# A change to a kernel

A Trainium2 kernel in Tile for eight cores. Each change is traced through the code before it is run; then its result is given, and at the end why.

## The inputs

From the reference program:

~~~python
kernel_name = 'mk_conv_preact_d2_conv_nhwc96_b5f0bb'
~~~

The reference program's inputs, by name, type and shape, before any split over the cores:

~~~text
x: bfloat16 [64, 56, 56, 96]
L0_conv_w_qkv: bfloat16 [96, 288]
L0_conv_b_qkv: bfloat16 [288]
L0_conv_rel_pos: bfloat16 [3, 169]
L0_conv_w_out: bfloat16 [96, 96]
L0_conv_b_out: bfloat16 [96]
L1_conv_in_proj_w: bfloat16 [384, 96]
L1_conv_conv_w: bfloat16 [192, 1, 3, 3]
L1_conv_conv_b: bfloat16 [192]
L1_conv_x_proj_weight: bfloat16 [4, 38, 192]
L1_conv_dt_projs_weight: bfloat16 [4, 192, 6]
L1_conv_dt_projs_bias: bfloat16 [4, 192]
L1_conv_A_logs: bfloat16 [768, 16]
L1_conv_Ds: bfloat16 [768]
L1_conv_ln_gamma: bfloat16 [192]
L1_conv_ln_beta: bfloat16 [192]
L1_conv_out_proj_w: bfloat16 [96, 192]
~~~

## The kernel

This version passes the check below. Parts that the changes do not touch are left out, as marked.

~~~python
import numpy as np
import concourse.bass as bass
import concourse.tile as tile
from concourse import mybir
F16, F32, BF = mybir.dt.float16, mybir.dt.float32, mybir.dt.bfloat16
AL = mybir.AluOpType
AF = mybir.ActivationFunctionType
AX = mybir.AxisListType
PSUM = bass.MemoryType.PSUM
NB = 8
HW = 3136
# ... lines 12 to 30 stand in the diff
            if i // 3 == j // 3:
                grp[i, j] = 1.0 / 3.0
# ... lines 33 to 49 stand in the diff
    nc.sync.dma_start(out=g.id16[:], in_=t_id[:, :])
    idf = wp.tile([128, 128], F32, name="idf")
# ... lines 52 to 59 stand in the diff
    nc.sync.dma_start(out=g.cen[:].rearrange("p a b -> p (a b)"), in_=t_cen[:, :])
    g.onesb = wp.tile([96, 96], BF, name="onesb")
    nc.vector.memset(g.onesb[:], 1.0)
    g.zero = wp.tile([128, 1], F32, name="zero")
    nc.vector.memset(g.zero[:], 0.0)
    g.eps5 = wp.tile([128, 1], F32, name="eps5")
    nc.vector.memset(g.eps5[:], 1e-5)
    with tc.tile_pool(name="setup", bufs=1) as sp, tc.tile_pool(name="setup_ps", bufs=2, space=PSUM) as pp:
        def load(name, shape, src, dtype=None):
            b = sp.tile(shape, BF, name=name + "_b")
            nc.sync.dma_start(out=b[:], in_=src)
            if dtype is None:
                return b
            return b
        with nc.allow_non_contiguous_dma(reason="small weights"):
            wq = load("wqkv", [96, 288], ins["L0_conv_w_qkv"][:, :])
            g.wqkv = wp.tile([96, 288], F16, name="wqkv")
            nc.vector.tensor_copy(g.wqkv[:], wq[:])
            wo = load("wout", [96, 96], ins["L0_conv_w_out"][:, :])
            g.wout = wp.tile([96, 96], F16, name="wout")
            nc.vector.tensor_copy(g.wout[:], wo[:])
            bq = load("bqkv", [96, 3], ins["L0_conv_b_qkv"][:].rearrange("(s c) -> c s", s=3))
            g.bqkv = wp.tile([96, 3], F32, name="bqkv")
            nc.vector.tensor_copy(g.bqkv[:], bq[:])
            g.bqs = wp.tile([96, 1], F32, name="bqs")
            nc.vector.tensor_scalar_mul(g.bqs[:], g.bqkv[:, 0:1], float(32 ** -0.5))
            bv16 = sp.tile([96, 1], F16, name="bv16")
            nc.vector.tensor_copy(bv16[:], g.bqkv[:, 2:3])
            bo = load("bout", [96, 1], ins["L0_conv_b_out"][:].rearrange("(c o) -> c o", o=1))
            pb = pp.tile([96, 1], F32, name="pb", tag="pp")
            nc.tensor.matmul(pb[:], g.wout[:], bv16[:], start=True, stop=True)
            g.bout = wp.tile([96, 1], F32, name="bout")
            nc.vector.tensor_tensor(g.bout[:], pb[:], bo[:], AL.add)
            rb = sp.tile([128, 3, 49], BF, name="rb")
            nc.vector.memset(rb[:], 0.0)
            rp = ins["L0_conv_rel_pos"][:, :]
            for half in range(2):
                for i in range(7):
                    for gg in range(3):
                        src = _ap(rp, 13 * i + 169 * gg, [[1, 7], [13, 7], [1, 7]])
                        p0 = half * 64 + i * 7
                        nc.scalar.dma_start(out=rb[p0:p0 + 7, gg, :].rearrange("p (a b) -> p a b", a=7), in_=src)
            g.relb = wp.tile([128, 3, 8, 49], BF, name="relb")
            for w in range(8):
                nc.vector.tensor_copy(g.relb[:, :, w, :], rb[:, :, ::-1])
            inw = load("inw", [96, 4, 96], ins["L1_conv_in_proj_w"][:, :].rearrange("(q p) c -> p q c", p=96))
            inw16 = sp.tile([96, 4, 96], F16, name="inw16")
            nc.vector.tensor_copy(inw16[:], inw[:])
            cw = load("cw", [96, 2, 9], ins["L1_conv_conv_w"][:, :, :, :].rearrange("(h p) o a b -> p h (o a b)", h=2))
            cwf = sp.tile([96, 2, 9], F32, name="cwf")
            nc.vector.tensor_copy(cwf[:], cw[:])
            g.wtap = wp.tile([96, 2, 9, 96], F16, name="wtap")
            g.wz = wp.tile([96, 2, 96], F16, name="wz")
            for hf in range(2):
                for tap in range(9):
                    sc = sp.tile([96, 96], F16, name="sc", bufs=2)
                    nc.vector.tensor_scalar_mul(sc[:], inw16[:, hf, :], cwf[:, hf, tap:tap + 1])
                    pt = pp.tile([96, 96], F16, name="pt", tag="pp")
                    nc.tensor.transpose(pt[:], sc[:], g.id16[0:96, 0:96])
                    nc.vector.tensor_copy(g.wtap[:, hf, tap, :], pt[:])
                pt = pp.tile([96, 96], F16, name="pt", tag="pp")
                nc.tensor.transpose(pt[:], inw16[:, 2 + hf, :], g.id16[0:96, 0:96])
                nc.vector.tensor_copy(g.wz[:, hf, :], pt[:])
            cb = load("cb", [96, 2], ins["L1_conv_conv_b"][:].rearrange("(h p) -> p h", h=2))
            g.convb = wp.tile([96, 2], F32, name="convb")
            nc.vector.tensor_copy(g.convb[:], cb[:])
            xp = load("xp", [38, 4, 192], ins["L1_conv_x_proj_weight"][:, :, :].rearrange("k c d -> c k d"))
            xp16 = sp.tile([38, 4, 192], F16, name="xp16")
            nc.vector.tensor_copy(xp16[:], xp[:])
            xbc = load("xbc", [32, 4, 192], ins["L1_conv_x_proj_weight"][:, 6:38, :].rearrange("k c d -> c k d"))
            xbc16 = sp.tile([32, 4, 192], F16, name="xbc16")
            nc.vector.tensor_copy(xbc16[:], xbc[:])
# ... lines 132 to 162 stand in the diff
            g.dsel = wp.tile([96, 2, 96], F16, name="dsel")
            for hf in range(2):
                nc.vector.tensor_scalar_mul(g.dsel[:, hf, :], g.id16[0:96, 0:96], dsum[:, hf:hf + 1])
            lg = load("lg", [96, 2], ins["L1_conv_ln_gamma"][:].rearrange("(h p) -> p h", h=2))
            lb = load("lb", [96, 2], ins["L1_conv_ln_beta"][:].rearrange("(h p) -> p h", h=2))
            g.lng = wp.tile([96, 2], F32, name="lng")
            g.lnb = wp.tile([96, 2], F32, name="lnb")
            nc.vector.tensor_copy(g.lng[:], lg[:])
            nc.vector.tensor_copy(g.lnb[:], lb[:])
            ow = load("ow", [96, 192], ins["L1_conv_out_proj_w"][:, :])
            ow16 = sp.tile([96, 192], F16, name="ow16")
            nc.vector.tensor_copy(ow16[:], ow[:])
            g.wop = wp.tile([96, 2, 96], F16, name="wop")
            for hf in range(2):
                pt = pp.tile([96, 96], F16, name="pt", tag="pp")
                nc.tensor.transpose(pt[:], ow16[:, hf * 96:hf * 96 + 96], g.id16[0:96, 0:96])
                nc.vector.tensor_copy(g.wop[:, hf, :], pt[:])
def _gn_coeffs(nc, g, sp, pp, mv, n):
    m2 = sp.tile([96, n, 2], F32, name="gn_m2", bufs=2)
    nc.vector.tensor_tensor(m2[:, :, 1], mv[:, :, 0], mv[:, :, 0], AL.mult)
    nc.vector.tensor_tensor(m2[:, :, 1], m2[:, :, 1], mv[:, :, 1], AL.add)
    nc.vector.tensor_copy(m2[:, :, 0], mv[:, :, 0])
    ps = pp
    nc.tensor.matmul(ps[:, 0:2 * n], g.grp[:], m2[:].rearrange("p n t -> p (n t)"), start=True, stop=True)
    gm = sp.tile([96, n, 2], F32, name="gn_gm", bufs=2)
    nc.vector.tensor_copy(gm[:].rearrange("p n t -> p (n t)"), ps[:, 0:2 * n])
    var = sp.tile([96, n], F32, name="gn_var", bufs=2)
    nc.vector.tensor_tensor(var[:], gm[:, :, 0], gm[:, :, 0], AL.mult)
    nc.vector.tensor_tensor(var[:], gm[:, :, 1], var[:], AL.subtract)
    nc.vector.tensor_scalar_max(var[:], var[:], 0.0)
    nc.scalar.activation(var[:], var[:], AF.Ln, bias=g.eps5[0:96, :])
    scl = sp.tile([96, n], F32, name="gn_scl", bufs=2)
    nc.scalar.activation(scl[:], var[:], AF.Exp, scale=-0.5)
    sh = sp.tile([96, n], F32, name="gn_sh", bufs=2)
    nc.vector.tensor_tensor(sh[:], gm[:, :, 0], scl[:], AL.mult)
    nc.vector.tensor_scalar_mul(sh[:], sh[:], -1.0)
    return scl, sh
def _attention(tc, x, g):
    nc = tc.nc
    with (
        tc.tile_pool(name="at1", bufs=1) as p1,
        tc.tile_pool(name="at2", bufs=2) as p2,
        tc.tile_pool(name="at_ps", bufs=2, space=PSUM) as psA,
        tc.tile_pool(name="at_psS", bufs=1, space=PSUM) as psS,
        tc.tile_pool(name="at_psT", bufs=1, space=PSUM) as psT,
    ):
# ... lines 209 to 215 left out
        for pr in range(4):
            xt = xts[0]
            for im in range(2):
                b = pr * 2 + im
                for i in range(7):
                    src = x[b, i * 8:(i + 1) * 8, :, :].rearrange("h (j w) c -> j h (w c)", w=8)
                    p0 = im * 64 + i * 7
                    nc.sync.dma_start(out=xt[p0:p0 + 7, :, :, :].rearrange("p h w c -> p h (w c)"), in_=src)
            xT = p2.tile([96, 2, 8, 8, 49], BF, name="xT")
            for hh in range(8):
                pt = psA.tile([96, 8, 128], BF, name="pt", tag="A")
# ... lines 227 to 233 left out
            mv = p2.tile([96, 2, 2], F32, name="mv")
            for im in range(2):
                st = p2.tile([96, 8, 6], F32, name="st")
# ... lines 237 to 246 left out
            for hh in range(8):
# ... lines 248 to 252 left out
                nc.scalar.activation(q[:].rearrange("p i w n -> p i (w n)"), pq[:, :, 0:392], AF.Identity,
                                     bias=g.bqs[:], scale=float(32 ** -0.5))
# ... lines 255 to 258 left out
                nc.scalar.activation(k[:].rearrange("p i w n -> p i (w n)"), pk[:, :, 0:392], AF.Identity,
                                     bias=g.bqkv[:, 1:2])
                pv = psA.tile([128, 2, 512], F32, name="pv", tag="A")
# ... lines 262 to 309 left out
                for par in range(2):
                    dst = oo[:].rearrange("p i (w r) n -> p r i w n", r=2)[:, par]
# ... lines 312 to 315 left out
                po = psA.tile([96, 2, 512], F32, name="po", tag="A")
                for im in range(2):
                    nc.tensor.matmul(po[:, im, 0:392], g.wout[:], oo[:, im].rearrange("p w n -> p (w n)"), start=True, stop=True)
                for im in range(2):
                    b = pr * 2 + im
                    for i in range(7):
                        nc.vector.scalar_tensor_tensor(
                            x2v[:, i, hh, :, :, b].rearrange("p j w -> p w j"),
                            po[:, im, 0:392].rearrange("p (w i j) -> p w i j", w=8, i=7)[:, :, i, :], g.bout[:],
                            xT[:, im, hh, :, :].rearrange("p w (i j) -> p w i j", i=7)[:, :, i, :], AL.add, AL.add)
def _norm(tc, g):
    nc = tc.nc
    xp = g.xp
    with (
        tc.tile_pool(name="cv1", bufs=1) as p1,
        tc.tile_pool(name="cv2", bufs=2) as p2,
        tc.tile_pool(name="cv_pg", bufs=1, space=PSUM) as pgp,
    ):
# ... lines 334 to 336 left out
        nc.gpsimd.memset(xp[:, 1:57, 57, :], 0.0)
        mv = p1.tile([96, 8, 2], F32, name="mv2")
        for b in range(8):
            st = p2.tile([96, 7, 6], F32, name="st2")
            for j in range(7):
                nc.vector.bn_stats(st[:, j, :], g.x2[:, j * 448:(j + 1) * 448, b])
            nc.vector.bn_aggr(mv[:, b, :], st[:])
        pg = pgp.tile([96, 16], F32, name="pg2")
        scl, sh = _gn_coeffs(nc, g, p1, pg, mv, 8)
        x2r = g.x2[:].rearrange("p (y x) b -> p y x b", y=56)
        for b in range(8):
            for (lo, hi) in ((0, 28), (28, 56)):
                nc.vector.tensor_scalar(xp[:, 1 + lo:1 + hi, 1:57, b], x2r[:, lo:hi, :, b],
                                        scl[:, b:b + 1], sh[:, b:b + 1], AL.mult, AL.add)
def _conv(tc, g):
    nc = tc.nc
    xp = g.xp
    with (
        tc.tile_pool(name="cv3", bufs=2) as p2,
        tc.tile_pool(name="cv_ps", bufs=2, space=PSUM) as ps,
    ):
        for r in range(0, 56, 2):
            for hf in range(2):
                pu = ps.tile([96, 2, 512], F32, name="pu", tag="pu")
                for rr in range(2):
                    for tap in range(9):
# ... lines 363 to 579 stand in the diff
                with nc.allow_non_contiguous_dma(reason="windows"):
# ... lines 581 to 592 stand in the diff
            _post(tc, g, dst)
def kernel(tc, ins, outs):
    from concourse.kernels.custom_comms import collective
    nc = tc.nc
    out = outs[0]
    mine = nc.dram_tensor("mine", [8, 56, 56, 96], BF)
    every = nc.dram_tensor("every", [64, 56, 56, 96], BF)
    _body(tc, ins, mine)
    collective(tc, "AllGather", AL.bypass, [list(range(8))], [mine[:, :, :, :]], [every[:, :, :, :]])
    for r in range(8):
        nc.sync.dma_start(out=out[r * 8:(r + 1) * 8], in_=every[r * 8:(r + 1) * 8])
~~~

## The check

Each version is built for the chip and then run in the instruction-level simulator with its race detector on. The run must end, and the outputs must be finite and agree with the reference within bounds. A version can fail by a data race, a semaphore race, a deadlock, NaN or inf, wrong values, a read of memory that it has not written, or a refusal by the build. The simulator fills memory that was never written with NaN and refuses most reads of bytes that still belong to an earlier tile. Tile gives a tile its slot at its first write; tiles of one tag take their slots in the order in which the code first writes them, while other ready work may be reordered; a deadlock over slots is found when the kernel is built.

## Change 1, to the kernel above

~~~diff
--- before.py
+++ after.py
@@ -12,19 +12,12 @@
 C = 96
 TC = 16
 NCH = HW // TC
-TB = TC * NB
+RW = 352
 def input_shard_spec():
     return {"x": (("core_a", "core_b", "hbm"), None, None, None)}
 def _ap(t, offset, dims):
     return bass.AP(tensor=t.tensor, offset=t.offset + offset, ap=[list(d) for d in dims])
 def _consts():
-    d = np.arange(96)
-    mask = np.zeros((96, 12, 8), np.float16)
-    mask[d, d % 12, d // 12] = 1
-    ysel = np.zeros((128, 12, 96), np.float16)
-    for p in range(128):
-        for g in range(12):
-            ysel[p, g, (p % 8) * 12 + g] = 1
     grp = np.zeros((96, 96), np.float32)
     for i in range(96):
         for j in range(96):
@@ -33,17 +26,20 @@
     cen = np.zeros((96, 2, 96), np.float16)
     cen[:, 0, :] = np.eye(96) - 1.0 / 192
     cen[:, 1, :] = -1.0 / 192
-    return mask, ysel, grp, cen
+    p = np.arange(128)
+    mc = np.zeros((128, 8, 16), np.float16)
+    for i in p:
+        mc[i, i % 8] = 1
+    return mc, grp, cen
 class Ctx:
     pass
 def _setup(tc, ins, g):
     nc = tc.nc
-    mask_np, ysel_np, grp_np, cen_np = _consts()
+    mc_np, grp_np, cen_np = _consts()
     wp = g.wp
     t_id = nc.inline_tensor(np.eye(128, dtype=np.float16), name="c_id")
     t_idf = nc.inline_tensor(np.eye(128, dtype=np.float32), name="c_idf")
-    t_mask = nc.inline_tensor(mask_np.reshape(96, 96), name="c_mask")
-    t_ysel = nc.inline_tensor(ysel_np.reshape(128, 12 * 96), name="c_ysel")
+    t_mc = nc.inline_tensor(mc_np.reshape(128, 128), name="c_mc")
     t_grp = nc.inline_tensor(grp_np, name="c_grp")
     t_cen = nc.inline_tensor(cen_np.reshape(96, 192), name="c_cen")
     g.id16 = wp.tile([128, 128], F16, name="id16")
@@ -52,8 +48,12 @@
     nc.sync.dma_start(out=idf[:], in_=t_idf[:, :])
     g.idb = wp.tile([128, 128], BF, name="idb")
     nc.vector.tensor_copy(g.idb[:], idf[:])
-    g.ysel = wp.tile([128, 12, 96], F16, name="ysel")
-    nc.sync.dma_start(out=g.ysel[:].rearrange("p a b -> p (a b)"), in_=t_ysel[:, :])
+    g.mc8 = wp.tile([128, 8, 8, 16], F16, name="mc8")
+    nc.vector.memset(g.mc8[:], 0.0)
+    for b in range(8):
+        nc.vector.memset(g.mc8[:, b, b, :], 1.0)
+    g.mc = wp.tile([128, 8, 16], F16, name="mc")
+    nc.sync.dma_start(out=g.mc[:].rearrange("p a b -> p (a b)"), in_=t_mc[:, :])
     g.grp = wp.tile([96, 96], F32, name="grp")
     nc.sync.dma_start(out=g.grp[:], in_=t_grp[:, :])
     g.cen = wp.tile([96, 2, 96], F16, name="cen")
@@ -132,31 +132,34 @@
             wdt = load("wdt", [96, 4, 2, 6], ins["L1_conv_dt_projs_weight"][:, :, :].rearrange("k (h p) r -> p k h r", h=2))
             wdt16 = sp.tile([96, 4, 2, 6], F16, name="wdt16")
             nc.vector.tensor_copy(wdt16[:], wdt[:])
-            g.wbc = wp.tile([96, 2, 4, 32], F16, name="wbc")
-            g.wdl = wp.tile([96, 4, 2, 192], F16, name="wdl")
+            g.wcat = wp.tile([97, 2, 896], F16, name="wcat")
+            nc.vector.memset(g.wcat[96:97], 0.0)
             for k in range(4):
                 wdtT = sp.tile([6, 192], F16, name="wdtT", bufs=2)
                 for hf in range(2):
                     pt = pp.tile([96, 32], F16, name="pt", tag="pp")
                     nc.tensor.transpose(pt[:], xbc16[:, k, hf * 96:hf * 96 + 96], g.id16[0:32, 0:32])
-                    nc.vector.tensor_copy(g.wbc[:, hf, k, :], pt[:])
+                    nc.vector.tensor_copy(g.wcat[0:96, hf, 768 + k * 32:800 + k * 32], pt[:])
                     pt2 = pp.tile([6, 96], F16, name="pt2", tag="pp")
                     nc.tensor.transpose(pt2[:], wdt16[:, k, hf, :], g.id16[0:96, 0:96])
                     nc.vector.tensor_copy(wdtT[:, hf * 96:hf * 96 + 96], pt2[:])
                 for hf in range(2):
                     pw = pp.tile([96, 192], F32, name="pw", tag="pp")
                     nc.tensor.matmul(pw[:], xp16[0:6, k, hf * 96:hf * 96 + 96], wdtT[:], start=True, stop=True)
-                    nc.vector.tensor_copy(g.wdl[:, k, hf, :], pw[:])
-            db = load("db", [96, 4, 2], ins["L1_conv_dt_projs_bias"][:, :].rearrange("k (h p) -> p k h", h=2))
-            g.dtb = wp.tile([96, 4, 2], F32, name="dtb")
-            nc.vector.tensor_copy(g.dtb[:], db[:])
+                    nc.vector.tensor_copy(g.wcat[0:96, hf, k * 192:k * 192 + 192], pw[:])
+            db = sp.tile([97, 768], BF, name="db")
+            nc.sync.dma_start(out=db[96:97, :], in_=ins["L1_conv_dt_projs_bias"][:, :].rearrange("(o k) d -> o (k d)", o=1))
+            nc.vector.tensor_copy(g.wcat[96:97, 0, 0:768], db[96:97, :])
             al = load("al", [96, 8, 16], ins["L1_conv_A_logs"][:, :].rearrange("(q p) n -> p q n", p=96))
             ea = sp.tile([96, 8, 16], F32, name="ea")
             nc.scalar.activation(ea[:], al[:], AF.Exp)
-            g.nega = wp.tile([96, 8, 16], F16, name="nega")
-            nc.vector.tensor_scalar_mul(g.nega[:], ea[:], -1.0)
-            g.msk = wp.tile([96, 12, 8], F16, name="msk")
-            nc.sync.dma_start(out=g.msk[:].rearrange("p a b -> p (a b)"), in_=t_mask[:, :])
+            nega = sp.tile([96, 8, 8, 16], F16, name="nega")
+            nc.vector.tensor_scalar_mul(nega[:], ea[:, :, None, :].to_broadcast([96, 8, 8, 16]), -1.0)
+            g.abc = wp.tile([128, 4, 192], F16, name="abc")
+            for q in range(8):
+                pa_ = pp.tile([128, 96], F32, name="pa_", tag="pp")
+                nc.tensor.matmul(pa_[:], nega[:, q].rearrange("p b n -> p (b n)"), g.id16[0:96, 0:96], start=True, stop=True)
+                nc.vector.tensor_copy(g.abc[:, q // 2, (q % 2) * 96:(q % 2) * 96 + 96], pa_[:])
             ds = load("ds", [96, 4, 2], ins["L1_conv_Ds"][:].rearrange("(k h p) -> p k h", k=4, h=2))
             dsum = sp.tile([96, 2], F32, name="dsum")
             nc.vector.reduce_sum(dsum[:], ds[:].rearrange("p k h -> p h k"), axis=AX.X)
@@ -363,217 +366,339 @@
                         dy, dx = tap // 3, tap % 3
                         nc.tensor.matmul(pu[:, rr, 0:448], g.wtap[:, hf, tap, :], xp[:, r + rr + dy, dx:dx + 56, :],
                                          start=tap == 0, stop=tap == 8)
-                nc.scalar.activation(g.u[:, hf, r * 56:(r + 2) * 56, :].rearrange("p (a t) b -> p a (t b)", a=2),
+                nc.scalar.activation(g.u[0:96, hf, r * 56:(r + 2) * 56, :].rearrange("p (a t) b -> p a (t b)", a=2),
                                      pu[:, :, 0:448], AF.Silu, bias=g.convb[:, hf:hf + 1])
-            sz = p2.tile([96, 2, 2, 448], F16, name="sz")
+            sz = p2.tile([96, 2, 8, 2, 56], F16, name="sz")
             for hf in range(2):
                 pz = ps.tile([96, 2, 512], F32, name="pz", tag="pu")
                 for rr in range(2):
                     nc.tensor.matmul(pz[:, rr, 0:448], g.wz[:, hf, :], xp[:, 1 + r + rr, 1:57, :], start=True, stop=True)
-                nc.scalar.activation(sz[:, hf], pz[:, :, 0:448], AF.Silu)
+                for rr in range(2):
+                    nc.scalar.activation(sz[:, hf, :, rr, :], pz[:, rr, 0:448].rearrange("p (t b) -> p b t", b=8), AF.Silu)
             nc.sync.dma_start(out=g.sz_d[:, :, r * 448:(r + 2) * 448],
-                              in_=sz[:].rearrange("p h a t -> p h (a t)"))
-def _perm(u, k, t0, n):
-    if k == 0:
-        return u[:, t0:t0 + n, :]
-    if k == 2:
-        a = HW - t0 - n
-        return u[:, a:a + n, :][:, ::-1, :]
-    uv = u.rearrange("p (h w) b -> p w h b", w=56)
-    if k == 1:
-        return uv[:, t0 // 56, :, :]
-    return uv[:, 55 - t0 // 56, ::-1, :]
+                              in_=sz[:].rearrange("p h b a t -> p h (b a t)"))
 def _proj(tc, g):
     nc = tc.nc
     with (
-        tc.tile_pool(name="pj", bufs=3) as p,
-        tc.tile_pool(name="pj_ps", bufs=3, space=PSUM) as ps,
-        tc.tile_pool(name="pj_bc", bufs=1, space=PSUM) as pb,
+        tc.tile_pool(name="pj", bufs=2) as p,
+        tc.tile_pool(name="pj_ps", bufs=4, space=PSUM) as ps,
+        tc.tile_pool(name="pj_px", bufs=3, space=PSUM) as psx,
     ):
-        for G in range(28):
-            bc = pb.tile([128, 2, 512], F32, name="bc")
+        for R in range(28):
+            dl = p.tile([112, 4, 8, 192], F16, name="dl")
+            du = p.tile([112, 4, 8, RW], F16, name="du")
+            for b in range(8):
+                lh = [g.u[0:97 - hi, hi, R * 112:R * 112 + 112, b] for hi in range(2)]
+                px = psx.tile([112, 320], F32, name="px")
+                for j in range(2):
+                    pd = ps.tile([112, 384], F32, name="pd")
+                    for hi in range(2):
+                        nc.tensor.matmul(pd[:], lh[hi], g.wcat[0:97 - hi, hi, j * 384:j * 384 + 384],
+                                         start=hi == 0, stop=hi == 1)
+                    nc.scalar.activation(dl[:, 2 * j:2 * j + 2, b, :], pd[:].rearrange("p (k d) -> p k d", k=2), AF.Softplus)
+                for hi in range(2):
+                    nc.tensor.matmul(px[:, 0:128], lh[hi], g.wcat[0:97 - hi, hi, 768:896], start=hi == 0, stop=hi == 1)
+                for hi in range(2):
+                    nc.tensor.matmul(px[:, 128 + hi * 96:224 + hi * 96], lh[hi][0:96], g.id16[0:96, 0:96], start=True, stop=True)
+                ut = p.tile([112, 192], F16, name="ut", bufs=3)
+                nc.vector.tensor_copy(ut[:], px[:, 128:320])
+                nc.scalar.copy(du[:, :, b, 192:224], px[:, 0:128].rearrange("p (k n) -> p k n", k=4))
+                nc.vector.tensor_tensor(du[:, 0:3, b, 0:192], dl[:, 0:3, b], ut[:, None, :].to_broadcast([112, 3, 192]), AL.mult)
+                nc.gpsimd.tensor_tensor(du[:, 3, b, 0:192], dl[:, 3, b], ut[:], AL.mult)
+                for kk, eng in ((0, nc.vector), (2, nc.gpsimd)):
+                    eng.tensor_tensor(du[:, kk:kk + 2, b, 224:352].rearrange("p k (b n) -> p k b n", b=8),
+                                      g.mc8[0:112, b, None].to_broadcast([112, 2, 8, 16]),
+                                      du[:, kk:kk + 2, b, None, 192:208].to_broadcast([112, 2, 8, 16]), AL.mult)
             for k in range(4):
-                for s in range(2):
-                    t0 = G * 112 + s * 56
-                    for hi in range(2):
-                        nc.tensor.matmul(bc[k * 32:k * 32 + 32, s, 0:448], g.wbc[:, hi, k, :], _perm(g.u[:, hi], k, t0, 56),
-                                         start=hi == 0, stop=hi == 1, tile_position=(0, k * 32))
-            bs = p.tile([128, 896], F16, name="bs")
-            nc.vector.tensor_copy(bs[:].rearrange("p (a t) -> p a t", a=2), bc[:, :, 0:448])
-            for k in range(4):
-                nc.sync.dma_start(out=g.bc_d[G * 7:G * 7 + 7, :, k, :].rearrange("c n t -> n c t"),
-                                  in_=bs[k * 32:k * 32 + 32].rearrange("p (c t) -> p c t", c=7))
-            for k in range(4):
-                for hf in range(2):
-                    pd = ps.tile([96, 2, 512], F32, name="pd")
-                    for s in range(2):
-                        t0 = G * 112 + s * 56
-                        for hi in range(2):
-                            nc.tensor.matmul(pd[:, s, 0:448], g.wdl[:, k, hi, hf * 96:hf * 96 + 96], _perm(g.u[:, hi], k, t0, 56),
-                                             start=hi == 0, stop=hi == 1)
-                    dl = p.tile([96, 2, 448], F16, name="dl")
-                    nc.scalar.activation(dl[:], pd[:, :, 0:448], AF.Softplus, bias=g.dtb[:, k, hf:hf + 1])
-                    du = p.tile([96, 2, 448], F16, name="du")
-                    for s in range(2):
-                        t0 = G * 112 + s * 56
-                        eng = nc.vector if s == 0 else nc.gpsimd
-                        eng.tensor_tensor(du[:, s].rearrange("p (t b) -> p t b", b=8), dl[:, s].rearrange("p (t b) -> p t b", b=8),
-                                          _perm(g.u[:, hf], k, t0, 56), AL.mult)
-                    nc.sync.dma_start(out=g.dl_d[G * 7:G * 7 + 7, :, k * 2 + hf, :].rearrange("c p t -> p c t"),
-                                      in_=dl[:].rearrange("p a t -> p (a t)").rearrange("p (c t) -> p c t", c=7))
-                    nc.sync.dma_start(out=g.du_d[G * 7:G * 7 + 7, k * 2 + hf].rearrange("c p t -> p c t"),
-                                      in_=du[:].rearrange("p a t -> p (a t)").rearrange("p (c t) -> p c t", c=7))
+                if k % 2 == 0:
+                    spans = [(0, 112, R * 112, 1)]
+                else:
+                    spans = [(0, 56, 2 * R, 56), (56, 112, 2 * R + 1, 56)]
+                for lo, hi_, p0, sw in spans:
+                    nc.sync.dma_start(out=_ap(g.dl_d[:, :, :, :], k * NB * HW * 192 + p0 * 192,
+                                              [[sw * 192, hi_ - lo], [HW * 192, 8], [1, 192]]), in_=dl[lo:hi_, k])
+                    nc.sync.dma_start(out=_ap(g.du_d[:, :, :, :], (k * HW + p0) * NB * RW,
+                                              [[sw * NB * RW, hi_ - lo], [1, 8 * RW]]), in_=du[lo:hi_, k].rearrange("p b c -> p (b c)"))
 def _scan(tc, g):
     nc = tc.nc
+    NG = TC // 4
+    nch = g.nch
+    ROW = NB * RW
+    PR = (0, 8, 32, 40)
     with (
         tc.tile_pool(name="sc1", bufs=1) as p1,
         tc.tile_pool(name="sc2", bufs=2) as p2,
-        tc.tile_pool(name="sc_ps", bufs=2, space=PSUM) as ps,
-        tc.tile_pool(name="sc_py", bufs=1, space=PSUM) as psy,
+        tc.tile_pool(name="sc3", bufs=3) as p3,
+        tc.tile_pool(name="sc_h", bufs=3, space=PSUM) as psh,
+        tc.tile_pool(name="sc_y", bufs=2, space=PSUM) as psy,
     ):
-        g.asel = p1.tile([96, 8, 12, 128], F16, name="asel")
-        for q in range(8):
-            for gg in range(12):
-                nc.gpsimd.tensor_tensor(
-                    g.asel[:, q, gg, :].rearrange("p (n e) -> p n e", n=16),
-                    g.nega[:, q, :, None].to_broadcast([96, 16, 8]),
-                    g.msk[:, gg, None, :].to_broadcast([96, 16, 8]), AL.mult)
-        h = [p1.tile([128, 48, TB], F16, name=f"h{j}") for j in range(2)]
-        for j in range(2):
-            nc.vector.memset(h[j][:, :, TB - 8:TB], 0.0)
-        for c in range(NCH):
-            dl = p2.tile([96, 8, TB], F16, name="dl")
-            nc.sync.dma_start(out=dl[:], in_=g.dl_d[c])
-            bb = p2.tile([128, 4, TB], F16, name="bb")
-            cc = p2.tile([128, 4, TB], F16, name="cc")
-            src = g.bc_d[c]
-            nc.sync.dma_start(out=bb[:].rearrange("p k t -> p (k t)"), in_=_ap(src, 0, [[4 * TB, 16], [0, 8], [1, 4 * TB]]))
-            nc.sync.dma_start(out=cc[:].rearrange("p k t -> p (k t)"), in_=_ap(src, 16 * 4 * TB, [[4 * TB, 16], [0, 8], [1, 4 * TB]]))
-            a = [p2.tile([128, 48, TB], F16, name=f"a{j}") for j in range(2)]
-            b = [p2.tile([128, 48, TB], F16, name=f"b{j}") for j in range(2)]
-            for j in range(2):
-                for q in range(4):
-                    kh = j * 4 + q
-                    src = g.du_d[c, kh]
-                    nc.sync.dma_start(out=b[j][:, q * 12:q * 12 + 12, :].rearrange("p g t -> p (g t)"),
-                                      in_=_ap(src, 0, [[0, 16], [12 * TB, 8], [1, 12 * TB]]))
-            for j in range(2):
-                for q in range(4):
-                    kh = j * 4 + q
-                    pp = ps.tile([128, 3, 512], F32, name="pp")
-                    for gg in range(12):
-                        nc.tensor.matmul(pp[:, gg // 4, (gg % 4) * TB:(gg % 4 + 1) * TB], g.asel[:, kh, gg, :], dl[:, kh, :],
-                                         start=True, stop=True)
-                    nc.scalar.activation(a[j][:, q * 12:q * 12 + 12, :].rearrange("p g t -> p (g t)"),
-                                         pp[:].rearrange("p a b -> p (a b)"), AF.Exp)
-            for j in range(2):
-                for kk in range(2):
-                    k = j * 2 + kk
-                    sl = b[j][:, kk * 24:kk * 24 + 24, :]
-                    nc.gpsimd.tensor_tensor(sl, sl, bb[:, None, k, :].to_broadcast([128, 24, TB]), AL.mult)
-            for t in range(TC):
-                cur = slice(t * 8, t * 8 + 8)
-                prv = slice(TB - 8, TB) if t == 0 else slice(t * 8 - 8, t * 8)
-                for j in range(2):
-                    nc.vector.tensor_tensor(h[j][:, :, cur], a[j][:, :, cur], h[j][:, :, prv], AL.mult)
-                for j in range(2):
-                    nc.vector.tensor_tensor(h[j][:, :, cur], h[j][:, :, cur], b[j][:, :, cur], AL.add)
-            for j in range(2):
-                for kk in range(2):
-                    k = j * 2 + kk
-                    nc.vector.tensor_tensor(a[j][:, kk * 24:kk * 24 + 24, :], h[j][:, kk * 24:kk * 24 + 24, :],
-                                            cc[:, None, k, :].to_broadcast([128, 24, TB]), AL.mult)
-            for hf in range(2):
-                py = psy.tile([96, 4, TB], F32, name=f"py{hf}")
-                for j in range(2):
-                    for gg in range(12):
-                        nc.tensor.matmul(py[:, 2 * j:2 * j + 2, :], g.ysel[:, gg, :],
-                                         a[j][:].rearrange("p (k g) t -> p k g t", k=2)[:, :, hf * 12 + gg, :],
-                                         start=gg == 0, stop=gg == 11)
-                ys = p2.tile([96, 4, TB], F16, name=f"ys{hf}")
-                nc.scalar.copy(ys[:, 0:2, :], py[:, 0:2, :])
-                nc.scalar.copy(ys[:, 2:4, :].rearrange("p k (t b) -> p k t b", b=8),
-                               py[:, 2:4, :].rearrange("p k (t b) -> p k t b", b=8)[:, :, ::-1, :])
-                t0 = c * TC
-                r0 = HW - t0 - TC
-                nc.sync.dma_start(out=g.y_d[:, 0, hf, t0 * 8:(t0 + TC) * 8], in_=ys[:, 0, :])
-                nc.sync.dma_start(out=g.y_d[:, 2, hf, r0 * 8:(r0 + TC) * 8], in_=ys[:, 2, :])
-                for k, s0 in ((1, t0), (3, r0)):
-                    yv = g.y_d[:, k, hf, :].rearrange("p (h w b) -> p w h b", w=56, b=8)
-                    i = 0
-                    while i < TC:
-                        w, hh = (s0 + i) // 56, (s0 + i) % 56
-                        n = min(TC - i, 56 - hh)
-                        nc.gpsimd.dma_start(out=yv[:, w, hh:hh + n, :], in_=ys[:, k, i * 8:(i + n) * 8].rearrange("p (t b) -> p t b", b=8))
-                        i += n
+        cz = [p1.tile([128, NG, 4, 2, 2, 64], F16, name=f"cz{i}") for i in range(2)]
+        for t in cz:
+            nc.gpsimd.memset(t[:], 0.0)
+        bbs = [p1.tile([64, 8 * NG, 8, 16], F16, name=f"bb{i}") for i in range(2)]
+        drs = [p1.tile([64, 8 * NG, 2, 192], F16, name=f"dr{i}") for i in range(2)]
+        for t in bbs + drs:
+            nc.gpsimd.memset(t[:], 0.0)
+        m0 = p1.tile([128, 4, 192], F16, name="m0")
+        nc.vector.memset(m0[:], 0.0)
+        CH = {}
+        def load2(c):
+            if c % 2 or c >= nch:
+                return []
+            o = CH[c]
+            todo = []
+            n2 = min(2, nch - c) * NG
+            o.du = p2.tile([128, 2 * NG, 224], F16, name="dut")
+            o.dr = drs[(c // 2) % 2]
+            o.bb = bbs[(c // 2) % 2]
+            for k in range(4):
+                off, sg = (k * HW + c * TC) * ROW, ROW
+                if k >= 2:
+                    off, sg = (k * HW + HW - 1 - c * TC) * ROW, -ROW
+                todo.append((o.dr[PR[k]:PR[k] + 8, 0:4 * n2, k % 2, :],
+                             _ap(g.du_d[:, :, :, :], off, [[RW, 8], [sg, 4 * n2], [1, 192]])))
+                todo.append((o.bb[PR[k]:PR[k] + 8, 0:4 * n2].rearrange("p t b n -> p t (b n)"),
+                             _ap(g.du_d[:, :, :, :], off + 224, [[RW, 8], [sg, 4 * n2], [1, 128]])))
+                off4 = off if k < 2 else off - 3 * ROW
+                todo.append((o.du[k * 32:k * 32 + 32, 0:n2],
+                             _ap(g.du_d[:, :, :, :], off4, [[RW, 32], [4 * sg, n2], [1, 224]])))
+            return todo
+        def issue(todo, n):
+            for out, in_ in todo[:n]:
+                nc.sync.dma_start(out=out, in_=in_)
+            del todo[:n]
+        def load(c):
+            o = Ctx()
+            CH[c] = o
+            o.ad = p3.tile([128, 4, TC, 192], F16, name="ad")
+            o.e = CH[c - c % 2]
+            for k in range(4):
+                pos = c * TC if k < 2 else HW - TC - c * TC
+                nc.sync.dma_start(out=o.ad[:, k].rearrange("p t d -> p (t d)"),
+                                  in_=_ap(g.dl_d[:, :, :, :], k * NB * HW * 192 + pos * 192, [[HW * 192, 8], [0, 16], [1, TC * 192]]))
+        def prep_masks(c):
+            o = CH[c]
+            du = o.e.du[:, (c % 2) * NG:(c % 2) * NG + NG]
+            cbd = p2.tile([128, NG, 8, 16], F16, name="cbd")
+            nc.vector.tensor_tensor(cbd[:], g.mc[:, None].to_broadcast([128, NG, 8, 16]),
+                                    du[:, :, None, 208:224].to_broadcast([128, NG, 8, 16]), AL.mult)
+            o.cbd = cbd
+            bc = p2.tile([128, NG, 16], F16, name="bcp")
+            nc.vector.tensor_tensor(bc[:], du[:, :, 192:208], du[:, :, 208:224], AL.mult)
+            o.cb = p2.tile([128, NG], F32, name="cbs")
+            nc.vector.reduce_sum(o.cb[:], bc[:], axis=AX.X)
+            o.dcb = p2.tile([128, NG, 128], F16, name="dcb")
+            for gi in range(NG):
+                nc.scalar.activation(o.dcb[:, gi], g.id16[:], AF.Copy, scale=o.cb[:, gi:gi + 1])
+        def prep_y(c, gi):
+            o = CH[c]
+            yc = psy.tile([128, 512], F32, name="yc")
+            nc.tensor.matmul(yc[:, 256:384], o.cbd[:, gi].rearrange("p b n -> p (b n)"), g.id16[:], start=True, stop=True)
+            nc.tensor.matmul(yc[:, 0:192], o.dcb[:, gi], o.e.du[:, (c % 2) * NG + gi, 0:192], start=True, stop=False)
+            z = cz[c % 2]
+            for k1 in range(2):
+                dst = z[:, gi, 0, 0, k1, :]
+                dst = _ap(dst, 32 * k1, [list(dst.ap[0]), [128, 2], [256 + 8, 4], [1, 8]])
+                nc.scalar.copy(dst, yc[:, 256:384].rearrange("p (k l j b) -> p k l j b", k=2, l=2, j=4)[:, :, k1])
+            return yc
+        def prodA(c, i):
+            o = CH[c]
+            if i % 2 == 0:
+                sl = o.ad[:, 0:2, i:i + 2, :]
+                nc.gpsimd.tensor_tensor(sl, sl, g.abc[:, 0:2, None, :].to_broadcast([128, 2, 2, 192]), AL.mult)
+            elif i % 4 == 1:
+                lo = TC - 3 - i
+                sl = o.ad[:, 2, lo + 1:lo + 4, :]
+                nc.gpsimd.tensor_tensor(sl, sl, g.abc[:, 2, None, :].to_broadcast([128, 3, 192]), AL.mult)
+                sl = o.ad[:, 2, lo, :]
+                nc.vector.tensor_tensor(sl, sl, g.abc[:, 2, :], AL.mult)
+            else:
+                lo = TC - 1 - i
+                sl = o.ad[:, 3, lo:lo + 4, :]
+                nc.vector.tensor_tensor(sl, sl, g.abc[:, 3, None, :].to_broadcast([128, 4, 192]), AL.mult)
+        def expA(c, gi, kk):
+            o = CH[c]
+            lo = gi * 4 if kk == 0 else TC - 4 - gi * 4
+            sl = o.ad[:, kk * 2:kk * 2 + 2, lo:lo + 4, :]
+            nc.scalar.activation(sl, sl, AF.Exp)
+        nst = nch * TC
+        Y, H, M = {}, {}, {}
+        def jk(s, k):
+            return (s % 4) if k < 2 else 3 - (s % 4)
+        def outer(s):
+            if s >= nst:
+                return
+            c, gi = s // TC, (s % TC) // 4
+            o = CH[c]
+            H[s] = [psh.tile([128, 512], F32, name=f"h{i}") for i in range(2)]
+            for q in range(2):
+                r0 = q * 32
+                nc.tensor.matmul(H[s][q][:, 0:384],
+                                 o.e.bb[r0:r0 + 32, s % (2 * TC)].rearrange("p b n -> p (b n)"),
+                                 o.e.dr[r0:r0 + 32, s % (2 * TC)].rearrange("p k d -> p (k d)"), start=True, stop=False, tile_position=(r0, 0))
+        def mul(s):
+            c, i = s // TC, s % TC
+            if s == 0:
+                M[s] = m0
+                return
+            o = CH[c]
+            m = p2.tile([128, 4, 192], F16, name="m", bufs=10)
+            M[s] = m
+            h = H.pop(s - 1)
+            ir = TC - 1 - i
+            nc.vector.tensor_tensor(m[:, 0:2], o.ad[:, 0:2, i, :], h[0][:, 0:384].rearrange("p (k d) -> p k d", k=2), AL.mult)
+            nc.vector.tensor_tensor(m[:, 2:4], o.ad[:, 2:4, ir, :], h[1][:, 0:384].rearrange("p (k d) -> p k d", k=2), AL.mult)
+        def ident(s):
+            for q in range(2):
+                nc.tensor.matmul(H[s][q][:, 0:384], g.id16[:], M[s][:, 2 * q:2 * q + 2].rearrange("p k d -> p (k d)"), start=False, stop=True)
+        def ymm(s):
+            c, gi = s // TC, (s % TC) // 4
+            yc = Y[s // 4]
+            for k in (0, 2, 1, 3):
+                r0 = k // 2 * 64
+                nc.tensor.matmul(yc[r0:r0 + 64, 0:192], cz[c % 2][:, gi, jk(s, k), k // 2, k % 2, :], M[s][:, k],
+                                 start=False, stop=s % 4 == 3 and k % 2 == 1, tile_position=(0, r0))
+            del M[s]
+        load(0)
+        issue(load2(0), 99)
+        load(1)
+        todo = []
+        for i in range(TC):
+            prodA(0, i)
+        for gi in range(NG):
+            expA(0, gi, 0)
+            expA(0, gi, 1)
+        prep_masks(0)
+        outer(0)
+        YS = {}
+        ET = mybir.EngineType
+        sched = tc.manual_schedule(engines={ET.PE, ET.DVE, ET.Activation, ET.Pool, ET.SP})
+        sched.__enter__()
+        def step(s):
+            c, i = s // TC, s % TC
+            live = s < nst
+            if live and i == 0 and c + 2 < nch:
+                load(c + 2)
+                todo.extend(load2(c + 2))
+            if live:
+                mul(s)
+                if c + 1 < nch:
+                    prodA(c + 1, i)
+                    if i == 9:
+                        prep_masks(c + 1)
+                if i >= 3:
+                    issue(todo, 1)
+                ident(s)
+                if s % 2 == 0:
+                    outer(s + 1)
+                    outer(s + 2)
+            if s % 2 == 1:
+                for y in (s - 3, s - 2):
+                    if 0 <= y < nst:
+                        ymm(y)
+            n = s // 4
+            if s % 4 == 0 and s < nst:
+                Y[n] = prep_y(n // NG, n % NG)
+            if s % 4 == 3 and c + 1 < nch:
+                expA(c + 1, i // 4, 0)
+            if s % 4 == 1 and s >= 5 and (s - 2) // TC + 1 < nch:
+                expA((s - 2) // TC + 1, ((s - 2) % TC) // 4, 1)
+            if s % 4 == 2 and s >= 6:
+                gy = (s - 6) // 4
+                if gy < nst // 4:
+                    cy, gi = gy // NG, gy % NG
+                    if gi == 0:
+                        YS[cy] = p2.tile([128, NG, 192], F16, name="ys")
+                    ys = YS[cy]
+                    nc.scalar.copy(ys[:, gi, :], Y.pop(gy)[:, 0:192])
+                    if gi == NG - 1:
+                        YR = NB * 192
+                        for k in range(4):
+                            off, sg = (k * HW + cy * TC) * YR, 4 * YR
+                            if k >= 2:
+                                off, sg = (k * HW + HW - 4 - cy * TC) * YR, -4 * YR
+                            nc.sync.dma_start(out=_ap(g.y_d[:, :, :, :], off, [[192, 32], [sg, NG], [1, 192]]),
+                                              in_=ys[k * 32:k * 32 + 32])
+        for s in range(nst + 8):
+            step(s)
+        sched.__exit__(None, None, None)
 def _post(tc, g, dst):
     nc = tc.nc
     with (
-        tc.tile_pool(name="po", bufs=3) as p,
-        tc.tile_pool(name="po_ps", bufs=2, space=PSUM) as ps,
-        tc.tile_pool(name="po_p1", bufs=1, space=PSUM) as ps1,
+        tc.tile_pool(name="po", bufs=2) as p,
+        tc.tile_pool(name="po_a", bufs=2, space=PSUM) as psa,
+        tc.tile_pool(name="po_t", bufs=2, space=PSUM) as pst,
+        tc.tile_pool(name="po_f", bufs=2, space=PSUM) as psf,
     ):
-        for r in range(56):
-            cols = slice(r * 448, r * 448 + 448)
-            yy = p.tile([96, 4, 2, 448], F16, name="yy")
-            nc.sync.dma_start(out=yy[:], in_=g.y_d[:, :, :, cols])
-            sz = p.tile([96, 2, 448], F16, name="szp")
-            nc.sync.dma_start(out=sz[:], in_=g.sz_d[:, :, cols])
-            uu = p.tile([96, 2, 448], F16, name="uu")
-            nc.sync.dma_start(out=uu[:], in_=g.u_d[:, :, cols])
-            xx = p.tile([96, 448], BF, name="xx")
-            nc.sync.dma_start(out=xx[:], in_=g.x2_d[:, cols])
-            ysum = p.tile([96, 2, 448], F16, name="ysum")
-            pa = ps.tile([96, 2, 512], F32, name="pa", tag="pa")
-            for hf in range(2):
-                for k in range(4):
-                    nc.tensor.matmul(pa[:, hf, 0:448], g.id16[0:96, 0:96], yy[:, k, hf, :], start=k == 0, stop=False)
-                nc.tensor.matmul(pa[:, hf, 0:448], g.dsel[:, hf, :], uu[:, hf, :],
-                                 start=False, stop=True)
-            nc.scalar.copy(ysum[:], pa[:, :, 0:448])
-            pc = ps.tile([96, 2, 512], F32, name="pc", tag="pa")
-            for hf in range(2):
-                nc.tensor.matmul(pc[:, hf, 0:448], g.cen[:, 0, :], ysum[:, hf, :], start=True, stop=False)
-                nc.tensor.matmul(pc[:, hf, 0:448], g.cen[:, 1, :], ysum[:, 1 - hf, :], start=False, stop=True)
-            sq = p.tile([96, 2, 448], BF, name="sq")
-            nc.scalar.activation(sq[:], pc[:, :, 0:448], AF.Square)
-            pvv = ps1.tile([96, 448], F32, name="pvv")
-            for hf in range(2):
-                nc.tensor.matmul(pvv[:], g.onesb[:], sq[:, hf, :], start=hf == 0, stop=hf == 1)
-            lv = p.tile([96, 448], F32, name="lv")
-            nc.scalar.activation(lv[:], pvv[:], AF.Ln, bias=g.eps5[0:96, :], scale=1.0 / 192)
-            rstd = p.tile([96, 448], F32, name="rstd")
-            nc.scalar.activation(rstd[:], lv[:], AF.Exp, scale=-0.5)
-            yn = p.tile([96, 2, 448], F16, name="yn")
-            nc.vector.tensor_tensor(yn[:], pc[:, :, 0:448], rstd[:, None, :].to_broadcast([96, 2, 448]), AL.mult)
-            for hf in range(2):
-                nc.vector.tensor_scalar(yn[:, hf, :], yn[:, hf, :], g.lng[:, hf:hf + 1], g.lnb[:, hf:hf + 1], AL.mult, AL.add)
-            nc.vector.tensor_tensor(yn[:], yn[:], sz[:], AL.mult)
-            pf = ps1.tile([112, 4, 96], F32, name="pf")
-            for q in range(4):
-                qs = slice(q * 112, q * 112 + 112)
+        for R in range(28):
+            cols = slice(R * 896, R * 896 + 896)
+            yt = p.tile([112, 4, 8, 192], F16, name="yt")
+            for k in range(4):
+                if k % 2 == 0:
+                    spans = [(0, 112, R * 112, 1)]
+                else:
+                    spans = [(0, 56, 2 * R, 56), (56, 112, 2 * R + 1, 56)]
+                for lo, hi, p0, sw in spans:
+                    nc.sync.dma_start(out=yt[lo:hi, k].rearrange("p b d -> p (b d)"),
+                                      in_=_ap(g.y_d[:, :, :, :], (k * HW + p0) * NB * 192, [[sw * NB * 192, hi - lo], [1, NB * 192]]))
+            sz = p.tile([96, 2, 8, 112], F16, name="szp")
+            nc.sync.dma_start(out=sz[:].rearrange("p h b t -> p h (b t)"), in_=g.sz_d[:, :, cols])
+            uu = p.tile([96, 2, 112, 8], F16, name="uu")
+            nc.sync.dma_start(out=uu[:].rearrange("p h t b -> p h (t b)"), in_=g.u_d[:, :, cols])
+            xx = p.tile([96, 112, 8], BF, name="xx")
+            nc.sync.dma_start(out=xx[:].rearrange("p t b -> p (t b)"), in_=g.x2_d[:, cols])
+            o = p.tile([112, 8, 96], BF, name="o")
+            for h4 in range(2):
+                pa = psa.tile([112, 2, 512], F32, name="pa")
+                pv = [pa[:, i // 2, (i % 2) * 192:(i % 2) * 192 + 192] for i in range(4)]
+                st = p.tile([112, 4, 6], F32, name="st")
+                mv = p.tile([112, 4, 2], F32, name="mv")
+                for i in range(4):
+                    b = h4 * 4 + i
+                    for k in range(4):
+                        nc.tensor.matmul(pv[i], g.id16[0:112, 0:112], yt[:, k, b, :], start=k == 0, stop=False)
+                    for hf in range(2):
+                        nc.tensor.matmul(pv[i][:, hf * 96:hf * 96 + 96], uu[:, hf, :, b], g.dsel[:, hf, :], start=False, stop=hf == 1)
+                    nc.vector.bn_stats(st[:, i, :], pv[i])
+                    nc.vector.bn_aggr(mv[:, i, :], st[:, i, :])
+                rstd = p.tile([112, 4], F32, name="rstd")
+                nc.scalar.activation(rstd[:], mv[:, :, 1], AF.Ln, bias=g.eps5[0:112, :])
+                nc.scalar.activation(rstd[:], rstd[:], AF.Exp, scale=-0.5)
+                nm = p.tile([112, 4], F32, name="nm")
+                nc.vector.scalar_tensor_tensor(nm[:], mv[:, :, 0], -1.0, rstd[:], AL.mult, AL.mult)
+                yn = p.tile([112, 4, 192], F16, name="yn")
+                for i in range(4):
+                    nc.scalar.activation(yn[:, i], pv[i], AF.Identity, bias=nm[:, i:i + 1], scale=rstd[:, i:i + 1])
+                pt = pst.tile([96, 2, 4, 112], F16, name="pt")
+                for i in range(4):
+                    for hf in range(2):
+                        nc.tensor.transpose(pt[:, hf, i, :], yn[:, i, hf * 96:hf * 96 + 96], g.id16[0:112, 0:112])
+                yg = p.tile([96, 2, 4, 112], F16, name="yg")
                 for hf in range(2):
-                    nc.tensor.matmul(pf[:, q, :], yn[:, hf, qs], g.wop[:, hf, :], start=hf == 0, stop=False)
-                nc.tensor.matmul(pf[:, q, :], xx[:, qs],
-                                 g.idb[0:96, 0:96], start=False, stop=True)
-            o = p.tile([112, 4, 96], BF, name="o")
-            nc.vector.tensor_copy(o[:], pf[:])
-            for q in range(4):
-                nc.sync.dma_start(out=dst[:, r, q * 14:q * 14 + 14, :].rearrange("b w c -> w b c"), in_=o[:, q, :])
+                    nc.vector.tensor_scalar(yg[:, hf], pt[:, hf], g.lng[:, hf:hf + 1], g.lnb[:, hf:hf + 1], AL.mult, AL.add)
+                nc.vector.tensor_tensor(yg[:], yg[:], sz[:, :, h4 * 4:h4 * 4 + 4, :], AL.mult)
+                pf = psf.tile([112, 4, 96], F32, name="pf")
+                for i in range(4):
+                    b = h4 * 4 + i
+                    for hf in range(2):
+                        nc.tensor.matmul(pf[:, i, :], yg[:, hf, i, :], g.wop[:, hf, :], start=hf == 0, stop=False)
+                    nc.tensor.matmul(pf[:, i, :], xx[:, :, b], g.idb[0:96, 0:96], start=False, stop=True)
+                nc.scalar.copy(o[:, h4 * 4:h4 * 4 + 4, :], pf[:])
+            nc.sync.dma_start(out=dst[:, 2 * R:2 * R + 2, :, :].rearrange("b h w c -> (h w) b c"), in_=o[:])
 def _body(tc, ins, dst):
     nc = tc.nc
     g = Ctx()
+    g.nch = NCH
     g.sz_d = nc.dram_tensor("sz_d", [96, 2, HW * 8], F16)
-    g.dl_d = nc.dram_tensor("dl_d", [NCH, 96, 8, TB], F16)
-    g.du_d = nc.dram_tensor("du_d", [NCH, 8, 96, TB], F16)
-    g.bc_d = nc.dram_tensor("bc_d", [NCH, 32, 4, TB], F16)
-    g.y_d = nc.dram_tensor("y_d", [96, 4, 2, HW * 8], F16)
+    g.dl_d = nc.dram_tensor("dl_d", [4, NB, HW, 192], F16)
+    g.du_d = nc.dram_tensor("du_d", [4, HW, NB, RW], F16)
+    g.y_d = nc.dram_tensor("y_d", [4, HW, NB, 192], F16)
     g.u_d = nc.dram_tensor("u_d", [96, 2, HW * 8], F16)
     g.x2_d = nc.dram_tensor("x2_d", [96, HW * 8], BF)
     with tc.tile_pool(name="wp", bufs=1) as wp:
         g.wp = wp
         _setup(tc, ins, g)
-        with tc.tile_pool(name="xpp", bufs=1) as xpp:
+        with tc.tile_pool(name="xpp", bufs=1, side="right") as xpp:
             g.xp = xpp.tile([96, 58, 58, 8], F16, name="xp")
             with tc.tile_pool(name="x2p", bufs=1) as xp:
                 g.x2 = xp.tile([96, HW, 8], BF, name="x2")
@@ -581,12 +706,16 @@
                     _attention(tc, ins["x"], g)
                 nc.sync.dma_start(out=g.x2_d[:, :], in_=g.x2[:].rearrange("p t b -> p (t b)"))
                 _norm(tc, g)
-            with tc.tile_pool(name="up", bufs=1) as up:
-                g.u = up.tile([96, 2, HW, 8], F16, name="u")
-                _conv(tc, g)
-                for hf in range(2):
-                    nc.sync.dma_start(out=g.u_d[:, hf, :], in_=g.u[:, hf].rearrange("p t b -> p (t b)"))
-                _proj(tc, g)
+            up = tc.tile_pool(name="up", bufs=1)
+            upp = up.__enter__()
+            g.u = upp.tile([97, 2, HW, 8], F16, name="u")
+            nc.gpsimd.memset(g.u[96:97, 0].rearrange("p t b -> p (t b)"), 1.0)
+            _conv(tc, g)
+        for hf in range(2):
+            nc.sync.dma_start(out=g.u_d[:, hf, :], in_=g.u[0:96, hf].rearrange("p t b -> p (t b)"))
+        with nc.allow_non_contiguous_dma(reason="tokens"):
+            _proj(tc, g)
+        up.__exit__(None, None, None)
         with nc.allow_non_contiguous_dma(reason="columns"):
             _scan(tc, g)
         with nc.allow_non_contiguous_dma(reason="tokens"):
~~~

### Trace

1. Hunks in order.
- Constants: `TB` goes, `RW = 352` comes; `mask`/`ysel` become `mc` [128,8,16].
- Setup: `g.mc8`, `g.mc`, `g.wcat` [97,2,896] and `g.abc` [128,4,192] replace `ysel`, `wbc`, `wdl`, `dtb`, `nega` and `msk`.
- `_conv`: `sz` becomes batch-major; `u` is written on partitions 0:96.
- `_proj`: tokens on partitions; PSUM tags `pd` (4) and `px` (3); new layouts of `dl_d` and `du_d`.
- `_scan`: rewritten, state in PSUM (`h0`, `h1`, three slots each; `yc`, two), under `manual_schedule`.
- `_post`: tokens on partitions; `pa`, `pt`, `pf`.
- `_body`: `xpp` on the right side, `up` opened inside it and closed by hand, `u` of 97 partitions.

2. Setup. Row 96 of `wcat` is zeroed by `memset(g.wcat[96:97], 0.0)` and then holds the dt bias in half 0, columns 0:768. Rows 0:96 receive `pt` at 768+32k and `pw` at 192k, which covers 896. `db` is written only on partition 96 and read only there. `abc`: stationary `nega[:, q]` is [96,128] against the identity, so out[(b n), d] = -exp(A). Index q is 2k+half, which matches `q // 2, (q % 2) * 96`. Each operand has a writer.

3. PSUM space. Scan: 2×3 + 2 = 8 banks. Post: `pa` is two banks ×2, `pt` is 1792 B so one bank ×2, `pf` one ×2: 8. Proj: 4+3 = 7. All fit in eight.

4. SBUF in the scan, in bytes: `cz` 16384, `bb` 16384, `dr` 49152, `m0` 1536, `ad` 3×24576 = 73728, `dut` 7168, `cbd` 2048, `bcp` and `cbs` 320, `dcb` 2048, `m` 15360, `ys` 3072: 187200. `wp` sums to about 17408. The total is 204608 against about 212992 usable (the Trainium skill's SBUF page gives about 208 KiB). Proj: 100352 + 24576 + 45056 + 1152 + 17408 = 188544. Conv: 100352 + 53824 + 7168 + 17408 = 178752. All fit.

5. Proj matmuls. `lh[0]` has 97 rows, the last being ones from `nc.gpsimd.memset(g.u[96:97, 0]...)`; `lh[1]` has 96, and `wcat[0:97 - hi]` agrees. In `px`, columns 0:128 finish before the two `start=True` matmuls at 128 and 224. Does their clearing hurt? The PSUM page of the Trainium skill says that only bits clear, not data, and nothing accumulates onto 0:128 afterwards. GpSimd reads `dl`, `ut`, `mc8` and `du`, all SBUF.

6. Proj stores. For k odd, token 56·(row−2R)+w goes to scan position 56w+row: `(0, 56, 2 * R, 56), (56, 112, 2 * R + 1, 56)`. The largest position is 55+55·56 = 3135, inside HW. Columns 0:192 hold du, 192:208 B, 208:224 C, 224:352 masked B, all written before the store.

7. Scan loads. For k<2 partition j·8+b of `dut` is position 4g+j. For k≥2 `off - 3 * ROW` makes j ascend within a reversed group, and `jk` gives 3−s%4. The last chunk, c=195, k=2 starts `dl_d` at position 0; for load2(194) the reversed run goes from 31 to 0. Bounds hold. A negative DRAM step is used; the printed code does not show how the builder treats it in a DMA.

8. `dr` and `bb`. Lanes 0:8 hold k=0, 8:16 k=1, 32:40 k=2, 40:48 k=3; the rest were zeroed and never rewritten. The `outer` contraction over 32 rows therefore yields B·du per (b,n), k separated by `k % 2`. Twelve transfers are queued at an even chunk and issued one per step for i=3..14, those into `dr` and `bb` ahead of the first `outer` needing them, 16 or more steps later. Buffer `drs[0]` is refilled from step 35; its last reader, `outer(31)`, is issued at step 30.

9. Recurrence. `outer(s)` starts the bank, `ident(s)` adds M[s], `mul(s+1)` reads it: h = a·h + B·du. At s=0, M is the zero tile. Slots at s=2: `mul(2)` frees H[1], then `outer(3)` takes H[0]'s slot (freed by `mul(1)`) and `outer(4)` takes H[1]'s. Could a PE instruction wait on something later? No: each wait points to an earlier line, and `mul` precedes `outer` in `step`.

10. Other slots. `ad`: `load(c+2)` at step 16c takes the slot of chunk c−1, whose last reader is `mul(16c-1)`. `yc`: taken at 4n+8, the earlier one copied at 4n+6. `m`: last read at s+3 at most, ten slots. `cbd`(2) is written at step 25, `cbd`(0) last read at step 12. `dut`(4) is first written in steps 37 onward, after the chunk-1 reader at step 28. In program order no cycle forms.

11. `prodA`/`expA`. i=1 does k=2 rows 12..15, i=3 does k=3 rows 12..15, i=13 and 15 rows 0..3. `expA(...,1)` at s=5 takes gi 0, at s=17 gi 3 of chunk 1, rows 0..3, which `mul` first reads at i=12. No row is exponentiated before its product or read before its exponent.

12. Output of a group. `cbd` transposed lands in `yc[:, 256:384]`; then the `dcb` matmul starts columns 0:192. Its clearing spares the data of 256:384. ScalarE copies into `cz` through steps 128 (k half) and 264 (j), offset 32·k1; the largest index is 1023 of 1024. The columns 32·k1+8j+b match output rows of `ymm`. C·M plus (C·B)·du equals C·h. Is the same-bank access ordered? The tracker serialises two engines on one bank. The two column tiles 0 and 64 are different quadrants.

13. Row tiles. Does `outer` write one bank from two row tiles? q=0 goes to `h0`, q=1 to `h1`, so the banks differ. `ident` spans all rows and follows in queue order.

14. Tail. `range(nst + 8)`: step nst+1 runs `ymm` of the last two, nst+2 copies and stores the last group, and at nst+6 the guard `gy < nst // 4` stops it.

15. `_post`. In `pv[i]`, the 192-column group starts at k=0 and the two `dsel` matmuls cover 96 columns each, `stop=hf == 1`. Columns 0:96 get no stop of their own. By the PSUM page of the Trainium skill `last_mm` has no observable effect, and both halves carry every addend before `bn_stats`. `pt` offsets are multiples of 224 B, even pairs, so the 16-bit transposes land in place. sz columns `R*896` agree with the (b, 2×56) order written by `_conv`. (x−mean)·rstd is formed by scale and bias, eps added to the variance. The output store covers 112 rows of (h w).

16. Pools. `x2p` closes before `up` opens; `xpp` on the right closes while `up` stays open on the left; `up` closes before `_scan`. `TB`, `_perm`, `msk`, `dtb` and `ysel` keep no reader in the printed lines.

17. Weighing. No certain fault was met. Remaining risks are the negative DRAM steps, the raw access pattern into `cz`, and the half-covered stop in `pa`. The riskiest new access is the PSUM state rotation, closed by `h = H.pop(s - 1)` standing before `outer(s + 2)`. A pass is the forecast, with a refusal or an ordering fault the main alternatives.

Verdict before the run: it passes the check (chance of passing: 71 in 100).

### Result

The version passed the check.

## Why change 1 passed

A near version produced NaN or inf:

~~~text
concourse.bass_interp.WorkerFailure: Worker process crashed during simulation: 1 (exit code 1), 2 (exit code 1), 3 (exit code 1), 4 (exit code 1), 5 (exit code 1), 6 (exit code 1), 7 (exit code 1), 8 (exit code 1)
Worker 1 raised bass_rust.NonfiniteError: m_14092 has 614 nonfinite elements, 1.2491861979166665%
(The other workers' errors are in this exception's `raised`, and on stderr.)
~~~

From that version to this one:

~~~diff
--- before.py
+++ after.py
@@ -600,6 +600,8 @@
             if s % 4 == 0 and s < nst:
                 Y[n] = prep_y(n // NG, n % NG)
-            if s % 2 == 1 and c + 1 < nch and live:
-                expA(c + 1, i // 4, (i % 4) // 2)
+            if s % 4 == 3 and c + 1 < nch:
+                expA(c + 1, i // 4, 0)
+            if s % 4 == 1 and s >= 5 and (s - 2) // TC + 1 < nch:
+                expA((s - 2) // TC + 1, ((s - 2) % TC) // 4, 1)
             if s % 4 == 2 and s >= 6:
                 gy = (s - 6) // 4
~~~

What the near version broke is the order of product and exponential on `o.ad`. `expA(c, gi, 0)` takes rows 4gi to 4gi+3 of k = 0, 1. `prodA` multiplies those rows in two calls, `sl = o.ad[:, 0:2, i:i + 2, :]`, at i = 4gi and 4gi+2. `if s % 4 == 3 and c + 1 < nch:` stands after both. The reversed half is complete at i = 4gi+3 (k = 2 at 4gi+1, k = 3 at 4gi+3), and its exponential comes two steps later.

The near version called `expA(c + 1, i // 4, (i % 4) // 2)` at every odd step. At i = 1 that is kk = 0, rows 0 to 3, while rows 2 and 3 are multiplied only at i = 2. Those rows ended as exp(delta) times the negative `abc` value, not an exponential of the product. Where that factor's magnitude is above 1, it can make the state grow until the F16 tile `m` overflows. The values of A are not printed, so this last link is inferred; the nonfinite elements in `m` fit it.

The message names `m_14092`; 614 elements at 1.249% imply 49152 = 128·2·192, one half of `m`. Which half is not printed. Tile keeps these accesses to the same rows of `o.ad` in the order as written, so the values are wrong without a race. The rule comes from the code.

On a chip. No chip run of this version is shown, and a pass in the simulator leaves that open.

The trace in hindsight. The forecast was right. Step 11 decided it: "No row is exponentiated before its product" holds. Its numbers, however, walk only the k = 2 and 3 rows; the k = 0, 1 path, the one the near version broke, was not walked: for group 0 its products come at i = 0 and 2 and its exponential at i = 3. Step 17 instead named the PSUM rotation as the riskiest access. The pass settles the doubts left open: the negative DRAM steps of step 7, the raw access pattern into `cz`, and the `stop` covering half of each `pa` group in step 15. Step 4's `wp` total recounts to 17408 on the printed tiles.

To carry over. When in-place work on one tile is spread over software-pipelined steps, list for each row range the step of every write, and check that the consuming operation stands after the last of them, for each direction separately.
